# A change to a kernel

A Trainium2 kernel in Tile. Each change is traced through the code before it is run; then its result is given, and at the end why.

## The inputs

From the reference program:

~~~python
kernel_name = 'mk_gnn_resnorm_d1_gnn_r8_42d599'
_drawn_inputs = setup_inputs
def setup_inputs(seed: int=0):
    np.random.seed(seed)
    _w = jnp.asarray
    def _rec_inputs():
        import jax
        import jax.numpy as jnp
        _gk = jax.random.key(seed)
        x = -0.000202 + 1 * jax.random.normal(jax.random.fold_in(_gk, 1), (6250, 128), jnp.float32)
        src = jax.random.randint(jax.random.fold_in(_gk, 2), (100000,), 0, 6250, jnp.int32)
        dst = jnp.minimum((6250 * jax.random.uniform(jax.random.fold_in(_gk, 3), (100000,)) ** 2.0).astype(jnp.int32), 49999)
        _o = jnp.argsort(dst, stable=True)
        src = src[_o]
        dst = dst[_o]
        return (x, src, dst)
    x, src, dst = _rec_inputs()
    def _L0_gnn_setup():
        import jax, jax.numpy as jnp
        import numpy as np
        N_NODES = 6250
        N_EDGES = 100000
        NODE_DIM = 128
        HIDDEN = 256
        def _glorot(key, shape):
            fan_in, fan_out = (shape[0], shape[1])
            lim = np.sqrt(6.0 / (fan_in + fan_out)).astype(np.float32)
            return jax.random.uniform(key, shape, jnp.float32, -lim, lim)
        key = jax.random.key(seed)
        ks = jax.random.split(key, 12)
        node_features = jax.random.normal(ks[0], (N_NODES, NODE_DIM), jnp.float32)
        edge_index = jax.random.randint(ks[1], (2, N_EDGES), 0, N_NODES, jnp.int64)
        return {'node_features': node_features, 'edge_index': edge_index, 'Wm1': _glorot(ks[2], (2 * NODE_DIM, HIDDEN)), 'bm1': jnp.zeros((HIDDEN,), jnp.float32), 'Wm2': _glorot(ks[3], (HIDDEN, HIDDEN)), 'bm2': jnp.zeros((HIDDEN,), jnp.float32), 'Wm3': _glorot(ks[4], (HIDDEN, NODE_DIM)), 'bm3': jnp.zeros((NODE_DIM,), jnp.float32), 'Wn1': _glorot(ks[5], (2 * NODE_DIM, HIDDEN)), 'bn1': jnp.zeros((HIDDEN,), jnp.float32), 'Wn2': _glorot(ks[6], (HIDDEN, NODE_DIM)), 'bn2': jnp.zeros((NODE_DIM,), jnp.float32)}
    _L0_gnn_all = _L0_gnn_setup()
    _L0_gnn_in = {k: v for k, v in _L0_gnn_all.items() if k in ('Wm1', 'bm1', 'Wm2', 'bm2', 'Wm3', 'bm3', 'Wn1', 'bn1', 'Wn2', 'bn2')}
    del _L0_gnn_all
    return {'x': x, 'src': src, 'dst': dst, 'L0_gnn_Wm1': _L0_gnn_in['Wm1'], 'L0_gnn_bm1': _L0_gnn_in['bm1'], 'L0_gnn_Wm2': _L0_gnn_in['Wm2'], 'L0_gnn_bm2': _L0_gnn_in['bm2'], 'L0_gnn_Wm3': _L0_gnn_in['Wm3'], 'L0_gnn_bm3': _L0_gnn_in['bm3'], 'L0_gnn_Wn1': _L0_gnn_in['Wn1'], 'L0_gnn_bn1': _L0_gnn_in['bn1'], 'L0_gnn_Wn2': _L0_gnn_in['Wn2'], 'L0_gnn_bn2': _L0_gnn_in['bn2']}
def setup_inputs(seed=0):
    import zlib
    import numpy as np
    out = dict(_drawn_inputs(seed))
    spreads = {'L0_gnn_bm1': (0.0, 0.79),
     'L0_gnn_bm2': (0.0, 0.382),
     'L0_gnn_bm3': (0.0, 0.382),
     'L0_gnn_bn1': (0.0, 0.1),
     'L0_gnn_bn2': (0.0, 0.1)}
    factors = {}
    for name, (base, spread) in spreads.items():
        noise = np.random.default_rng([zlib.crc32(name.encode()), seed]).standard_normal(out[name].shape)
        drawn = base * np.exp(spread * noise) if base else spread * noise
        out[name] = jnp.asarray(drawn.astype(out[name].dtype))
    for name, factor in factors.items():
        out[name] = (out[name] * factor).astype(out[name].dtype)
    return out
~~~

## The kernel

This version passes the check below. Parts that the changes do not touch are left out, as marked.

~~~python
import math
from contextlib import ExitStack
import concourse.bass as bass
import concourse.tile as tile
from concourse import mybir
from concourse.bass import ds
from concourse.masks import make_identity
from concourse._compat import with_exitstack
F32 = mybir.dt.float32
BF16 = mybir.dt.bfloat16
I32 = mybir.dt.int32
AF = mybir.ActivationFunctionType
ALU = mybir.AluOpType
AX = mybir.AxisListType
ENG = mybir.EngineType
PSUM = bass.MemoryType.PSUM
DRAM = bass.MemoryType.DRAM
P = 128
EPS = 1e-5
NONE = 16384
WN = 32
WB = 21
LATE = 6
QUADS = 42 - LATE
HALVES = 54 - LATE
PAIRS = 80 - LATE
XS = 1
B_FIRST = 4
B_EARLY = 8
B_FROM = 10
# ... lines 31 to 48 left out
):
    nc = tc.nc
    N, D = x.shape
    E = src.shape[0]
    H = wm1.shape[1]
    HC = H // P
    GT = 4
    GE = GT * P
    HE = 2 * P
    NG = -(-E // GE)
    NGF = E // GE
    LAST = E - NGF * GE
    LT = -(-LAST // P)
    NT = -(-N // P)
    NTF = N // P
    NPAD = NT * P
    NQ = 2 * WN
    R = NG // 2
# ... lines 67 to 71 left out
    NACC = N + WN
    LE = LATE * 2 * GE
    GL = NG - 2 * LATE
    assert (E - LE) % 16 == 0 and GL % 4 == 0
    REGIONS = ((0, QUADS, GT), (QUADS, PAIRS, 2), (PAIRS, R - LATE, 1), (R - LATE, R - 2, GT), (R - 2, R, 2))
# ... lines 77 to 81 left out
    const = ctx.enter_context(tc.tile_pool(name="const", bufs=1))
    dram = ctx.enter_context(tc.tile_pool(name="dram", bufs=1, space=DRAM))
    srcT = const.tile([P, NG, GT], I32, name="srcT")
    srcX = const.tile([P, 2 * XS, GT], I32, name="srcX")
    srcP = const.tile([P, 4, GT], I32, name="srcP")
    dloc = const.tile([P, NG, GT], F32, name="dloc")
    starts_i = const.tile([WN + 1, NG * GT], I32, name="starts_i")
    tilei, uniti = starts_i[0:1], starts_i[WN:WN + 1]
    morei = const.tile([1, NG], I32, name="morei")
    again_i = const.tile([1, 1], I32, name="again_i")
    RT = 2 * GT
    least = const.tile([R, RT], F32, name="least")
    ints = const.tile([R, RT + 2], I32, name="ints")
    x_sb = const.tile([P, NT, D], F32, name="x_sb")
    xT = const.tile([P, NT * P], F32, name="xT")
    acc = const.tile([P, HC + 1, NACC], F32, name="acc")
    atab = dram.tile([NT * P, H], F32, name="atab")
    btab = dram.tile([NPAD, 3, H], BF16, name="btab")
    reltab = dram.tile([2, NG, HE], BF16, name="reltab")
    dpad = dram.tile([NG * GE], I32, name="dpad")
    basetab = dram.tile([NG * GT], F32, name="basetab")
    idle = const.tile([P, HE], BF16, name="idle")
    nc.vector.memset(idle, 0.0)
    ident = const.tile([P, P], F32, name="ident")
    make_identity(nc, ident)
    iota_n = const.tile([P, 1, WN], F32, name="iota_n")
    nc.gpsimd.iota(iota_n, pattern=[[0, 1], [1, WN]], base=0, channel_multiplier=0,
                   allow_small_or_imprecise_dtypes=True)
    iota_b = const.tile([P, 1, WN], F32, name="iota_b")
    nc.vector.tensor_copy(iota_b, iota_n)
    nc.vector.memset(iota_b[:, :, WB:], 4.0 * NONE)
    row_i = const.tile([P, 1], I32, name="row_i")
    nc.gpsimd.iota(row_i, pattern=[[0, 1]], base=0, channel_multiplier=1)
    in_pairs = const.tile([R, 1], F32, name="in_pairs")
    in_quads = const.tile([R, 1], F32, name="in_quads")
    in_halves = const.tile([R, 1], F32, name="in_halves")
    late = const.tile([R, 1], F32, name="late")
# ... lines 119 to 123 left out
    NB = 2 * P
    pieces = [(max(n0, WN), min(n0 + NB, N)) for n0 in range(0, N, NB)] + [(0, WN)]
    def due_row(n1):
        u = math.sqrt(n1 / N)
        return math.ceil((u + 5.5 * math.sqrt(u * (1 - u) / E)) * E / (2 * GE))
    assert due_row(WN) > LATE
    due = [min(due_row(n1), R) - LATE for _, n1 in pieces[:-1]] + [R]
    ended = const.tile([R, 1], F32, name="ended")
    nc.vector.memset(ended, 0.0)
    made = const.tile([R, 1], F32, name="made")
    nc.vector.tensor_scalar(made, row_i[:R], float(P), float(-P - WB - 1), op0=ALU.mult, op1=ALU.add)
    nc.vector.tensor_scalar(made, made, float(B_FIRST * P - WB - 1), float(N - 1), op0=ALU.max, op1=ALU.min)
    p_i = const.tile([P, 1], I32, name="p_i")
# ... lines 137 to 140 left out
    iota_p = const.tile([P, 1], F32, name="iota_p")
    past = const.tile([P, 1], F32, name="past")
# ... lines 143 to 145 left out
    row_of = const.tile([P, 1], F32, name="row_of")
# ... lines 147 to 152 left out
    eps = const.tile([P, 1], F32, name="eps")
    nc.vector.memset(eps, EPS)
    zero = const.tile([P, 1], F32, name="zero")
    nc.vector.memset(zero, 0.0)
    def load_rows(eng, t, edges):
        row = 2 * GE
        last = (E - LE) // row
        for r0, r1, e in ((0, last // 16 * 16, LE), (last // 16 * 16, last, LE + last // 16 * 16 * row), (R - LATE, R, 0)):
            eng.dma_start(t[r0:r1, :], edges[e:e + (r1 - r0) * row].rearrange("(r e) -> r e", e=row))
        eng.dma_start(t[last:last + 1, :E - LE - last * row], edges[LE + last * row:].rearrange("(r e) -> r e", r=1))
        assert last + 1 == R - LATE and 64 <= last
    w1 = const.tile([P, 2, H], F32, name="w1")
    w2 = const.tile([P, HC, H], F32, name="w2")
    w3 = const.tile([P, HC, D], F32, name="w3")
    b1 = const.tile([P, HC], F32, name="b1")
    b2 = const.tile([P, HC], F32, name="b2")
    nb2 = const.tile([P, 1, H], F32, name="nb2")
    b3 = const.tile([P, 1], F32, name="b3")
    b23 = const.tile([P, 1], F32, name="b23")
    bu1 = const.tile([P, HC], F32, name="bu1")
    wu1 = const.tile([P, 2, H], F32, name="wu1")
    wu2 = const.tile([P, HC, D], F32, name="wu2")
    bu2 = const.tile([P, 1, D], F32, name="bu2")
    x_flat = x_sb.rearrange("p t d -> p (t d)")
    NH = GT * (H + 1)
    h2s = [x_flat[:, k * NH:(k + 1) * NH].rearrange("p (j h) -> p j h", j=GT) for k in range(4)]
    SPARE = 4 * NH
# ... lines 180 to 183 left out
    def node_part(k, at, n):
        at = SPARE + k % 2 * 4 * NB + at * NB
        return x_flat[:, at:at + n * NB]
    acc_flat = acc.rearrange("p c n -> p (c n)")
    def scratch(at, n, p=P):
        return acc_flat[:p, at:at + n]
# ... lines 190 to 192 left out
    AT = 2 * NACC
    dst_f = scratch(AT + 5 * 2 * GE, 2 * GE, R).rearrange("r (s e) -> r s e", s=2)
    BT = 2 * GE * (XS + 1)
# ... lines 196 to 202 left out
        terms = bt[:, i:i + m]
# ... lines 204 to 212 left out
    def b_terms(t0, pbt, bt, rest):
        for last in (False, True):
            b_term(t0, pbt, bt, rest, last)
    def row_of_table(ap, n, k):
        return ap[:, :n * k].rearrange("o (r k) -> o r k", k=k)
    def first_rows():
        with nc.allow_non_contiguous_dma(reason="a few numbers a row"):
            nc.sync.dma_start(row_of_table(tilei, R, RT), ints[:, :RT])
    def more_rows():
        with nc.allow_non_contiguous_dma(reason="a few numbers a row"):
            u = 0
            for r0, r1, n in REGIONS:
                k = RT // n
                nc.sync.dma_start(row_of_table(uniti[:, u:], r1 - r0, k), ints[r0:r1, 0:RT:n])
                u += (r1 - r0) * k
            assert u == units
            nc.sync.dma_start(row_of_table(morei, R, 2), ints[:, RT:])
            nc.sync.dma_start(basetab.rearrange("(r k) -> r k", k=RT), least)
    edge = ExitStack()
    ld = edge.enter_context(tc.tile_pool(name="ld", bufs=4, side="right"))
    halves = [slice(h * NQ, (h + 1) * NQ) for h in range(2)]
    def places(q):
        rb = ld.tile([P, 4, HE], BF16, name="places", bufs=2)
        for h, half in enumerate(halves):
            rows = reltab[h, 4 * q:4 * q + 4].rearrange("(o g) e -> o g e", o=1)
            nc.sync.dma_start(rb[half], rows.to_broadcast([NQ, 4, HE]))
        return rb
    with tc.tile_pool(name="prep", bufs=1) as prep, tc.tile_pool(name="pp", bufs=3, space=PSUM) as pp, tc.tile_pool(
        name="pb", bufs=5, space=PSUM
    ) as pb:
        src_i, dst_i = (scratch(AT + k * 2 * GE, 2 * GE, R).bitcast(I32) for k in range(2))
        real, src_f, rel = (scratch(AT + k * 2 * GE, 2 * GE, R) for k in (2, 3, 4))
        assert AT + 6 * 2 * GE <= 3 * NACC
        tail = (E - LE) % (2 * GE)
        HEAD = 2 * XS * GT
        src_h = prep.tile([HEAD, P], I32, name="src_h")
        src_hf = prep.tile([HEAD, P], F32, name="src_hf")
        nc.vector.memset(src_i[64:, tail:], 0)
        nc.vector.memset(dst_i[64:, tail:], NONE)
        with tc.high_priority():
            nc.scalar.dma_start(w1, wm1.rearrange("(k p) h -> p k h", p=P))
            xb = x[:NTF * P, :].rearrange("(b p i) d -> p b i d", p=P, i=4)
            for i0 in (0, 2):
# ... lines 256 to 259 left out
            for n in (4, 8, 8, 8, 8, 8):
# ... lines 261 to 264 left out
                if t == 16:
                    load_rows(nc.sync, dst_i, dst)
                elif t == 32:
                    load_rows(nc.sync, src_i, src)
            assert t == NTF
            nc.sync.dma_start(x_sb[:N - NTF * P, NTF, :], x[NTF * P:, :])
        with nc.allow_non_contiguous_dma(reason="a bias, one value a partition"):
            nc.scalar.dma_start(b1, bm1.rearrange("(c p) -> p c", p=P))
        nc.sync.dma_start(nb2[:, 0, :], bm2.rearrange("(o h) -> o h", o=1).to_broadcast([P, H]))
        nc.sync.dma_start(w2, wm2.rearrange("(k p) h -> p k h", p=P))
        nc.vector.memset(xT[:, N:], 0.0)
        most = prep.tile([R, RT], F32, name="most")
        span_i = prep.tile([R, RT], I32, name="span_i")
        more = prep.tile([R, 2, RT], F32, name="more")
        offs = prep.tile([R, 2, RT], F32, name="offs")
        first_of = prep.tile([R, RT], F32, name="first_of")
        worst = prep.tile([R, 2, 2], F32, name="worst")
        def by_tile(ap):
            return ap.rearrange("r (k e) -> r k e", e=P)
        def index_work():
            nc.vector.tensor_reduce(least, by_tile(dst_i), AX.X, ALU.min)
            nc.vector.tensor_scalar(least, least, made, None, op0=ALU.min)
            yield
            nc.vector.scalar_tensor_tensor(real, dst_i, float(N), dst_i, op0=ALU.is_lt, op1=ALU.mult)
            yield
            nc.vector.tensor_reduce(most, by_tile(real), AX.X, ALU.max)
            yield
            nc.vector.tensor_tensor(most, most, least, op=ALU.max)
            nc.vector.tensor_sub(most, most, least)
            nc.vector.tensor_scalar(span_i, most, 5.0, 0.0, op0=ALU.subtract, op1=ALU.max)
            nc.vector.tensor_scalar(span_i, span_i, 4, None, op0=ALU.logical_shift_right)
            nc.vector.tensor_copy(more[:, 0], span_i)
            pair, quad = offs[:, 0], offs[:, 1]
# ... lines 298 to 301 left out
            nc.vector.tensor_tensor(quad.rearrange("r (k o) -> r k o", o=GT), first,
                                    first[:, :, :1].to_broadcast([R, 2, GT]), op=ALU.subtract)
            nc.vector.tensor_sub(quad, quad, pair)
            nc.vector.tensor_scalar(quad, quad, in_quads, None, op0=ALU.mult)
            nc.vector.scalar_tensor_tensor(quad, pair, in_pairs, quad, op0=ALU.mult, op1=ALU.add)
            nc.vector.tensor_scalar(pair, pair, in_halves, None, op0=ALU.mult)
            nc.vector.tensor_sub(first_of, least, pair)
            yield
            nc.vector.tensor_tensor(by_tile(rel.bitcast(BF16)[:, :2 * GE]), by_tile(dst_i),
                                    first_of.rearrange("r (k o) -> r k o", o=1).to_broadcast([R, RT, P]),
                                    op=ALU.subtract)
            nc.sync.dma_start(reltab.rearrange("h (r s) e -> r s h e", s=2),
                              rel.bitcast(BF16)[:, :2 * GE].rearrange("r (s h e) -> r s h e", s=2, h=2))
            yield
            for s in range(2):
                nc.vector.tensor_copy(src_f[:, s * GE:(s + 1) * GE].rearrange("r (u h e) -> r u h e", u=GT, h=2),
                                      src_i[:, s * GE:(s + 1) * GE].rearrange("r (h u e) -> r u h e", h=2, u=GT))
            yield
            over = more[:, 1]
            nc.vector.tensor_add(over, most, quad)
            nc.vector.tensor_add(first_of, most, pair)
            nc.vector.scalar_tensor_tensor(over, over, float(WB - WN), first_of, op0=ALU.add, op1=ALU.max)
            nc.vector.tensor_scalar(over, over, float(WB - 1), None, op0=ALU.subtract)
            nc.vector.scalar_tensor_tensor(over, quad, -1.0, over, op0=ALU.mult, op1=ALU.max)
            nc.vector.scalar_tensor_tensor(over, pair, -1.0, over, op0=ALU.mult, op1=ALU.max)
            nc.vector.tensor_scalar(first_of, least, ended, -1.0, op0=ALU.subtract, op1=ALU.mult)
            nc.vector.tensor_tensor(over, over, first_of, op=ALU.max)
            nc.vector.scalar_tensor_tensor(first_of, most, 1.0 - WN, least, op0=ALU.add, op1=ALU.add)
            nc.vector.scalar_tensor_tensor(over, first_of, late, over, op0=ALU.mult, op1=ALU.max)
            nc.vector.tensor_reduce(worst, more.rearrange("r t (s j) -> r t s j", s=2), AX.X, ALU.max)
            nc.vector.tensor_scalar(worst[:, 1], worst[:, 1], 0.0, 1.0, op0=ALU.max, op1=ALU.min)
            nc.vector.tensor_copy(ints[:, :RT], least)
            nc.vector.scalar_tensor_tensor(ints[:, RT:], worst[:, 0], 1.0, worst[:, 1], op0=ALU.add, op1=ALU.mult)
# ... lines 335 to 347 left out
        BLOCKS = -(-NT // 4)
        a_rows = [scratch(NACC + k * GT * H, GT * H).rearrange("p (i h) -> p i h", i=GT) for k in range(NACC // (GT * H))]
        def heads():
            ph = pp.tile([P, HEAD], F32, name="ph", tag="pp")
            nc.tensor.transpose(ph, src_hf, ident[:HEAD, :HEAD])
            nc.vector.tensor_copy(srcX.rearrange("p g j -> p (g j)"), ph)
            for g in range(2 * XS):
                for j in range(GT):
                    nc.gpsimd.indirect_dma_start(
                        out=x_rows[g][:, j, :], out_offset=None, in_=x[:, :],
                        in_offset=bass.IndirectOffsetOnAxis(ap=srcX[:, g, j:j + 1], axis=0))
        def products(t0, m, k):
            pbt = pb.tile([P, 2, H], F32, name="pbt")
            for a in range(m):
                nc.tensor.matmul(pbt[:, a, :], xT[:, (t0 + a) * P:(t0 + a + 1) * P], w1[:, k, :],
                                 start=True, stop=True)
            return pbt
        def a_table(t0, copy, rows):
            m = min(2, NT - t0)
            copy(rows[:, t0 % 4:t0 % 4 + m], products(t0, m, 0)[:, :m])
        def a_store(t0, rows):
            m = min(4, NT - t0)
            nc.sync.dma_start(atab[t0 * P:(t0 + m) * P, :].rearrange("(p i) h -> p i h", p=P), rows[:, :m])
        def turn(t0):
            m = min(4, NT - t0)
            pt = pp.tile([P, 4, P], F32, name="pt", tag="pp")
            for i in range(m):
                n = min(P, N - (t0 + i) * P)
                nc.tensor.transpose(pt[:, i, :n], x_sb[:n, t0 + i, :], ident[:n, :n])
            w = min(m * P, N - t0 * P)
            cut = 2 * P if t0 == 0 else w
            for copy, a, b in ((nc.scalar.copy, 0, cut), (nc.vector.tensor_copy, cut, w)):
                if a < b:
                    copy(xT[:, t0 * P + a:t0 * P + b], pt.rearrange("p i n -> p (i n)")[:, a:b])
        def source_columns(s):
            ps = pp.tile([P, GT, R], F32, name="ps", tag="pp")
            for j in range(GT):
                nc.tensor.transpose(ps[:, j, :], src_f[:, s * GE + j * P:s * GE + (j + 1) * P], ident[:R, :R])
            nc.vector.tensor_copy(srcT.rearrange("p (r s) j -> p s j r", s=2)[:, s], ps)
        def x_turn(g):
            px, xt = pp.tile([P, GT * P], F32, name="px", tag="pp"), x_turned[g % 2]
            for j in range(GT):
                nc.tensor.transpose(px[:, j * P:(j + 1) * P], x_rows[g][:, j, :], ident)
            (nc.vector.tensor_copy if g % 2 else nc.scalar.copy)(xt, px)
            return xt
        busy = pp.tile([P, 2, HE], F32, name="busy", tag="pp")
# ... lines 394 to 397 left out
        for k in range(4):
            nc.tensor.matmul(busy[:, k % 2], idle[:, :P], idle, start=True, stop=True)
        work = index_work()
        early = []
        for i in range(BLOCKS):
            tiles = range(4 * i, min(4 * i + 4, NT), 2)
            rows = a_rows[i % len(a_rows)]
            for n, t0 in enumerate(tiles):
                if n == (i == 0) and i + 1 < BLOCKS:
                    turn(4 * i + 4)
                a_table(t0, nc.vector.tensor_copy if n else nc.scalar.copy, rows)
            for _ in range(0 if i < 1 else 1):
                next(work, None)
            a_store(4 * i, rows)
            if i == BLOCKS - 5:
                first_rows()
            if BLOCKS - 4 <= i < BLOCKS - 2:
                source_columns(i - BLOCKS + 4)
            if BLOCKS - 7 <= i < BLOCKS - 5:
                t0, rest = (0, b_more) if i == BLOCKS - 7 else (2, b_last)
                early.append((t0, products(t0, 2, 1), b_first, rest))
                b_term(*early[-1], False)
            if i == BLOCKS - 5:
                first_places = places(0)
                for parts in early:
                    b_term(*parts, True)
        for _ in work:
            pass
        assert XS == 1 and B_FIRST == 4 and B_EARLY == 8
        xts = {g: x_turn(g) for g in range(2 * XS)}
        nc.vector.tensor_scalar(nb2, nb2, -1.0, None, op0=ALU.mult)
    def late_loads():
        nc.sync.dma_start(w3, wm3.rearrange("(k p) h -> p k h", p=P))
        nc.sync.dma_start(wu1, wn1.rearrange("(k p) h -> p k h", p=P))
        with nc.allow_non_contiguous_dma(reason="a bias, one value a partition"):
            nc.sync.dma_start(b2, bm2.rearrange("(c p) -> p c", p=P))
            nc.sync.dma_start(b3, bm3.rearrange("(c p) -> p c", p=P))
            nc.sync.dma_start(bu1, bn1.rearrange("(c p) -> p c", p=P))
        nc.sync.dma_start(wu2, wn2.rearrange("(k p) h -> p k h", p=P))
    with edge, tc.tile_pool(name="wk", bufs=2) as wk, tc.tile_pool(name="banks", bufs=8, space=PSUM) as banks:
        h2s.append(wk.tile([P, GT, H + 1], F32, name="h2_more", bufs=1))
        for t in h2s:
            nc.vector.memset(t[:, :, H:], 1.0)
        def bank():
            return banks.tile([P, 2, H], F32, name="bank")
        def flat_bank():
            return bank().rearrange("p t h -> p (t h)")
        def gather(idx):
            ag = ld.tile([P, GT, H], F32, name="rows")
            for j in range(GT):
                nc.gpsimd.indirect_dma_start(
                    out=ag[:, j, :], out_offset=None, in_=atab[:, :],
                    in_offset=bass.IndirectOffsetOnAxis(ap=idx[:, j:j + 1], axis=0))
            return ag
        def fetch(firsts, nk):
            bw = ld.tile([P, 2, H], BF16, name="terms", bufs=6)
            for j in range(0, len(firsts), 2 // nk):
                terms = btab[ds(firsts[j], WB + 1)].rearrange("n c h -> (n c) h")
                nc.sync.dma_start(bw[halves[j // 2], j % 2, :], terms[:NQ])
            return bw
        def hot_rows(rb):
            oht = wk.tile([P, 2, HE], BF16, name="oht")
            nc.vector.tensor_scalar(oht, rb, iota_p, None, op0=ALU.is_equal)
            return oht
        def hot_nodes(dl, ng, iota):
            oh = wk.tile([P, 2, GT, WN], F32, name="oh", bufs=6)
            nc.vector.tensor_tensor(oh[:, :ng].rearrange("p g j n -> p (g j) n"),
                                    iota.to_broadcast([P, ng * GT, WN]),
                                    dl.rearrange("p (j o) -> p j o", o=1).to_broadcast([P, ng * GT, WN]),
                                    op=ALU.is_equal)
            return oh
        def open_layer(ag, nt, xt=None):
            nh = nt // 2
            ph = [bank() for _ in range(nh)]
            for c in range(HC):
                if xt is not None:
                    for h in range(nh):
                        nc.tensor.matmul(ph[h][:, c, :], w1[:, 0, c * P:(c + 1) * P], xt[:, h * HE:(h + 1) * HE],
                                         start=(c == 0), stop=False, skip_group_check=True)
                    continue
                for u in range(GT):
                    for h in range(nh):
                        nc.tensor.matmul(ph[h][:, c, u * NQ:(u + 1) * NQ], ag[halves[h], u, c * P:(c + 1) * P],
                                         ident[halves[h], halves[h]], is_transpose=True,
                                         start=(c == 0 and u == 0), stop=False, skip_group_check=True)
            return ph
        def first_layer(ag, bw, oht, nt, nk, ph=None):
            nh = nt // 2
            if ph is None:
                ph = open_layer(ag, nt)
            n = HE // nk
            for c in range(HC):
                for k in range(nk):
                    for h in range(nh):
                        nc.tensor.matmul(ph[h][:, c, k * n:(k + 1) * n], bw[halves[h], k, c * P:(c + 1) * P],
                                         oht[halves[h], k * n:(k + 1) * n], start=False, stop=True,
                                         skip_group_check=True)
            h1 = wk.tile([P, HC, GE], F32, name="h1", bufs=3)
            for h in range(nh):
                for c in range(HC):
                    nc.scalar.activation(h1[:, c, h * HE:(h + 1) * HE], ph[h][:, c, :], AF.Relu, bias=b1[:, c:c + 1])
            return h1
        def second_layer(h1, h2, nt):
            for j0 in range(0, nt, 2):
                ph2 = bank()
                for j in range(j0, j0 + 2):
                    for c in range(HC):
                        nc.tensor.matmul(ph2[:, j - j0, :], h1[:, c, j * P:(j + 1) * P],
                                         w2[:, c, :], start=(c == 0), stop=(c == HC - 1))
                nc.vector.tensor_tensor(h2[:, j0:j0 + 2, :H], ph2, nb2.to_broadcast([P, 2, H]), op=ALU.max)
                if j0 == 0:
                    add_some()
        def sums(banks):
            pgs = []
            for windows in banks:
                pg = flat_bank()
                for t in range(max(map(len, windows))):
                    for w, tiles in enumerate(windows):
                        oh, h2 = tiles[t]
                        nc.tensor.matmul(pg[w * WN:(w + 1) * WN, :H + 1], oh, h2, start=(t == 0),
                                         stop=(t == len(tiles) - 1), skip_group_check=True)
                pgs.append(pg)
            return pgs
        def part_of(pgs, nts):
            part = wk.tile([P, 2, H + 1], F32, name="part", bufs=1)
            for i, (pg, nt) in enumerate(zip(pgs, nts)):
                nc.scalar.copy(part[:nt * WN, i], pg[:nt * WN, :H + 1])
            return part
        def turned(part, nts):
            pts = [flat_bank()[:, :2 * (HC + 1) * NQ].rearrange("p (g c q) -> p g c q", g=2, q=NQ) for _ in range(2)]
            for i, nt in enumerate(nts):
                for c in range(HC + 1):
                    for h in range(nt // 2):
                        rows = (part[halves[h], i, c * P:(c + 1) * P] if c < HC
                                else part[halves[h], i, H:].to_broadcast([NQ, P]))
                        nc.tensor.matmul(pts[h][:, i, c, :], rows, ident[halves[h], halves[h]], is_transpose=True,
                                         start=True, stop=True, skip_group_check=True)
            return pts
        adds = []
        def add_up(pts, firsts, nts):
            for h in range(2):
                for i in range(len(nts)):
                    for j in range(2 * h, min(2 * h + 2, nts[i])):
                        k = j % 2 * WN
                        adds.append((acc[:, :, ds(firsts[i][j], WN)], pts[h][:, i, :, k:k + WN]))
        def add_some(n=GT):
            for window, pt in adds[:n]:
                nc.vector.tensor_add(window, window, pt)
            del adds[:n]
        def load_bases(ap, n, engine):
            _, firsts = nc.values_load_multi_w_load_instructions(
                ap[:, :n], engines=(engine,), min_val=0, max_val=N - 1,
                skip_runtime_bounds_check_because="the least of a window's destinations, or that "
                "and further windows, held to the nodes")
            return list(firsts)
        NP = NG // 2
        NTS = [LT if g == GL - 1 else GT for g in range(NG)]
        st = {}
        def nk_of(g):
            return 1 if g < 2 * HALVES or g >= GL else 2
        def make_hot(p):
            ohts[p] = hot_rows(rels[p // 2][:, 2 * (p % 2):2 * (p % 2) + 2])
            make_nodes(p)
        def make_nodes(p):
            ohs[p] = hot_nodes(dloc[:, 2 * p:2 * p + 2, :].rearrange("p g j -> p (g j)"), 2, iota_n)
        def units_of(g):
            q, n = g // 2, wide_of[g]
            tiles = [(ohs[q][:, g % 2, j, :], h2s[g % len(h2s)][:, j, :]) for j in range(NTS[g])]
            return [tiles[j:j + n] for j in range(0, NTS[g], n)]
        PIECE = -(-NACC // 8)
        clears = [acc[:, c, k * PIECE:min((k + 1) * PIECE, NACC)] for c in reversed(range(HC + 1)) for k in range(8)]
        def clear(n):
            for k in range(n):
                if k % 2:
                    nc.scalar.copy(clears[0], zero.to_broadcast(list(clears[0].shape)))
                else:
                    nc.vector.memset(clears[0], 0.0)
                clears.pop(0)
        def shape_of(k):
            n0, n1 = pieces[k]
            n = 1 if n1 == N or n1 - n0 == WN else 2
            return n1 - n0, n, (n1 - n0) // n
        def strided(ap, k):
            w, n, r = shape_of(k)
            return ap.rearrange("p (n i) -> p i n", i=n)
        def x_of(k):
            n0, n1 = pieces[k]
            if n1 == N:
                return xT[:, n0:n1]
            at = n0 // (2 * NB) * 2 * NB
            part = slice((n0 - at) // 4, (n1 - at) // 4)
            if n1 - n0 == WN:
                return xT[:, at:at + 2 * NB].rearrange("p (q n) -> p q n", q=4)[:, :, part]
            return xT[:, at:at + 2 * NB].rearrange("p (j i n) -> p i j n", j=2, i=2)[:, :, :, part]
        def rows_of(tab, k):
            n0, n1 = pieces[k]
            return tab[n0:n1, :].rearrange("(p i) d -> p i d", i=shape_of(k)[1])
        def node_stage(k, apart):
            n0, n1 = pieces[k]
            w, n, r = shape_of(k)
            xr = wk.tile([P, 2, D], F32, name="xr")
# ... lines 599 to 627 left out
            for c in range(HC):
                nc.scalar.activation(u[:, c, :w], put[:, c, :w], AF.Relu, bias=bu1[:, c:c + 1])
            yield
            pot = flat_bank().rearrange("p (i d) -> p i d", d=D)
            for i in range(n):
                for c in range(HC):
                    nc.tensor.matmul(pot[:r, i, :], u[:, c, i * r:(i + 1) * r], wu2[:, c, :],
                                     start=(i == 0 and c == 0), stop=(c == HC - 1), skip_group_check=True)
            y = wk.tile([P, 2, D], F32, name="y")
            nc.vector.tensor_add(y[:r, :n], xr[:r, :n], pot[:r, :n])
            stats = wk.tile([P, 2, 6], F32, name="stats")
            mv = wk.tile([P, 2, 2], F32, name="mv")
# ... lines 640 to 642 left out
            sd = wk.tile([P, 2], F32, name="sd")
            nc.scalar.activation(sd[:r, :n], mv[:r, :n, 1], AF.Sqrt, bias=eps[:r])
            if apart:
                yield
            rs = wk.tile([P, 2], F32, name="rs")
            nc.vector.reciprocal(rs[:r, :n], sd[:r, :n])
            sh = wk.tile([P, 2], F32, name="sh")
            nc.vector.scalar_tensor_tensor(sh[:r, :n], mv[:r, :n, 0], -1.0, rs[:r, :n], op0=ALU.mult, op1=ALU.mult)
            for i in range(n):
                nc.scalar.activation(y[:r, i, :], y[:r, i, :], AF.Identity, bias=sh[:r, i:i + 1], scale=rs[:r, i:i + 1])
            yield
            nc.sync.dma_start(rows_of(out, k), y[:r, :n, :])
        def sources(g):
            return srcP[:, g % 4, :] if g > 4 and g % 2 else srcT[:, g, :]
        def pace(g):
            return srcP[:, g % 4, :], srcT[:, g, :]
        ohs, ohts, rels, jobs = {}, {}, {}, {}
        for r0, r1, n in REGIONS:
            m = GT if n == GT or n == 2 and r1 == PAIRS else 2
            for g in range(2 * r0, 2 * r1, m):
                jobs[g + m] = [range(k, k + min(n, m)) for k in range(g, g + m, n)]
        jobs[NG], jobs[NG + 1] = [[NG - 2]], [[NG - 1]]
        B_STEPS = B_FROM + 2 * (NT - B_EARLY) + 2
        added = {g: at + (3 if at < NG else 1) for at, gs in jobs.items() for k in gs for g in k}
        begins, step = {}, B_STEPS
        for k, r in enumerate(due):
            step = max(step, max(added[g] for g in range(min(2 * r, NG))))
            begins[step] = k
            step += 2
        assert max(begins) < NG + 7
        nodes, terms, rows = [], {}, {}
        def turn_sums(turning, at):
            if turning:
                part, gs, nws = turning
                firsts = [load_bases(uniti[0:1, unit_at[k]:unit_at[k] + n], n, ENG.DVE) for k, n in zip(gs, nws)]
                add_up(turned(part, nws), firsts, nws)
                if at > NG:
                    add_some(len(adds))
        def late_weights():
            late_loads()
            none = wk.tile([16, (NG * GE - E) // 16], I32, name="none", bufs=1)
            nc.vector.memset(none, NONE)
            for to, rows in ((dpad[E - LE:GL * GE], none), (dpad[:E - LE], dst[LE:]), (dpad[GL * GE:], dst[:LE])):
                nc.sync.dma_start(to.rearrange("(p e) -> p e", p=16),
                                  rows if rows is none else rows.rearrange("(p e) -> p e", p=16))
            nc.sync.dma_start(bu2[:, 0, :], bn2.rearrange("(o h) -> o h", o=1).to_broadcast([P, D]))
        def made_weights():
            most_more = wk.tile([1, 1], F32, name="most_more", bufs=1)
            nc.vector.tensor_reduce(most_more, morei, AX.X, ALU.max)
            nc.vector.tensor_scalar(again_i, most_more, 1.0, None, op0=ALU.min)
            pb3 = bank().rearrange("p t h -> p (t h)")[:, :1]
            for c in range(HC):
                nc.tensor.matmul(pb3, w3[:, c, :], b2[:, c:c + 1], start=(c == 0), stop=(c == HC - 1))
            nc.vector.tensor_add(b23, b3, pb3)
        turning = None
        rels[0] = first_places
        next_four = []
        def first_step():
            xts[0] = open_layer(None, NTS[0], xts[0])
            ohts[0] = hot_rows(rels[0][:, :2])
            for h in range(2):
                pd = flat_bank()[:, :GT * R].rearrange("p (j r) -> p j r", j=GT)
                for j in range(GT):
                    nc.tensor.transpose(pd[:, j, :], dst_f[:, h, j * P:(j + 1) * P], ident[:R, :R])
                nc.scalar.copy(dloc.rearrange("p (r s) j -> p s j r", s=2)[:, h], pd)
            make_nodes(0)
            for t0, rest in zip(range(B_FIRST, B_EARLY, 2), (b_more, b_last)):
                pbt = bank()
                for a in range(2):
                    nc.tensor.matmul(pbt[:, a, :], xT[:, (t0 + a) * P:(t0 + a + 1) * P], w1[:, 1, :],
                                     start=True, stop=True)
                next_four.append((t0, pbt, b_next, rest))
        def next_rows():
            for last in (False, True):
                for parts in next_four:
                    b_term(*parts, last)
        def node_step(k):
            if k in begins:
                nodes.append(node_stage(begins[k], begins[k] + 2 < len(pieces)))
            nodes[:] = [stage for stage in nodes if next(stage, nodes) is not nodes]
        def job_of(k, turning):
            if k in jobs:
                gs = jobs.pop(k)
                units_now = [[w for i in ks for w in units_of(i)] for ks in gs]
                nws = [len(u) for u in units_now]
                pgs = sums(units_now)
                turning = turn_sums(turning, k)
                turning = part_of(pgs, nws), [ks[0] for ks in gs], nws
            return turning
        for g in range(-4, NG + 14, 2):
            for i in range(g + 4, min(g + 6, NG)):
                terms[i] = fetch(load_bases(tilei[0:1, i * GT:(i + 1) * GT], NTS[i], ENG.SP), nk_of(i))
            if g < -2:
                continue
            if (g + 2) % 4 == 0 and g + 6 < NG:
                rels[(g + 6) // 4] = places((g + 6) // 4)
            if g < 0:
                continue
            if g >= NG:
                turning = turn_sums(turning, g)
            if g == 0:
                first_step()
            for k in (g, g + 1):
                if 1 <= k < NG:
                    xts[k] = open_layer(rows.pop(k, None), NTS[k], xts.get(k))
            for k in (g, g + 1):
                if k < NG:
                    s = st[k] = {}
                    s["h1"] = first_layer(None, terms.pop(k), ohts[k // 2][:, k % 2], NTS[k], nk_of(k), xts.pop(k))
                    if k == 0:
                        next_rows()
                    if k == 2:
                        nc.scalar.copy(*pace(5))
                    if 2 * XS <= k + 2 < NG:
                        rows[k + 2] = gather(sources(k + 2))
            if g + 2 < NG:
                make_hot(g // 2 + 1)
            if g < NG:
                turning = turn_sums(turning, g)
            for k in (g, g + 1):
                if k > NG + 1:
                    turning = turn_sums(turning, k)
                if 0 <= k - 1 < NG:
                    second_layer(st.pop(k - 1)["h1"], h2s[(k - 1) % len(h2s)], NTS[k - 1])
                if k < NG:
                    node_step(k)
                else:
                    turning = job_of(k, turning)
                if k % 2 == 0 and 2 <= k and k + 5 < NG:
                    nc.vector.tensor_copy(*pace(k + 5))
                if k >= NG:
# ... lines 774 to 780 left out
            t0 = B_EARLY + (g - B_FROM) // 2
            if g >= B_FROM and (g - B_FROM) % 4 == 0 and t0 < NT:
                pbt = bank()
                for a in range(min(2, NT - t0)):
                    nc.tensor.matmul(pbt[:, a, :], xT[:, (t0 + a) * P:(t0 + a + 1) * P], w1[:, 1, :],
                                     start=True, stop=True)
                b_terms(t0, pbt, b_rows, b_rest)
            if g == 18:
# ... lines 789 to 791 left out
            if g == NG + 2:
                with tc.high_priority():
                    again = nc.values_load(
                        again_i[0:1, 0:1], min_val=0, max_val=1,
                        skip_runtime_bounds_check_because="0 or 1, by its computation")
        assert not st and not adds and not jobs and not turning and not clears and not xts and not terms and not rows
        assert not nodes
        turns.close()
        order.close()
        dpad_row = dpad.rearrange("(o e) -> o e", o=1)
        with tc.If(again > 0, preferred_fallthrough_block=True, label="again"):
            with tc.For_i(0, NG, 1) as g:
# ... lines 804 to 806 left out
                dcol = wk.tile([P, GT], I32, name="dcol", bufs=1)
                bcol = wk.tile([P, GT], F32, name="bcol", bufs=1)
                dl = wk.tile([P, GT], F32, name="dl", bufs=1)
                db = wk.tile([P, HE], I32, name="db", bufs=1)
                with nc.allow_non_contiguous_dma(reason="a destination a partition"):
                    nc.sync.dma_start(dcol, dpad[ds(g * GE, GE)].rearrange("(j p) -> p j", p=P))
                for h, half in enumerate(halves):
                    nc.sync.dma_start(db[half], dpad_row[:, ds(g * GE + h * HE, HE)].to_broadcast([NQ, HE]))
                nc.sync.dma_start(bcol, basetab.rearrange("(o t) -> o t", o=1)[:, ds(g * GT, GT)].to_broadcast([P, GT]))
                nc.vector.tensor_sub(dl, dcol, bcol)
                with tc.For_i(0, more, 1):
                    idx = wk.tile([P, GT], I32, name="idx")
                    nc.vector.tensor_copy(idx, srcT[:, ds(g, 1), :].rearrange("p o j -> p (o j)"))
                    pbc = wk.tile([P, 2], F32, name="pbc")
                    for h, half in enumerate(halves):
                        nc.vector.tensor_scalar(pbc[half], bcol[half, 2 * h:2 * h + 2], iota_p[half], None, op0=ALU.add)
                    ti = wk.tile([1, GT], I32, name="ti")
                    nc.vector.tensor_scalar_min(ti, tilei[0:1, ds(g * GT, GT)], float(N - 1))
                    ag, bw = gather(idx), fetch(load_bases(ti, GT, ENG.SP), 2)
                    oht = wk.tile([P, 2, HE], BF16, name="oht")
                    for k in range(2):
                        nc.vector.tensor_scalar(oht[:, 0, k * P:(k + 1) * P], db[:, k * P:(k + 1) * P], pbc[:, k:k + 1],
                                                None, op0=ALU.is_equal)
                    oh = hot_nodes(dl, 1, iota_b)
                    h1 = first_layer(ag, bw, oht[:, 0], GT, 2)
                    second_layer(h1, h2s[0], GT)
                    part = part_of(sums([[[(oh[:, 0, j, :], h2s[0][:, j, :])] for j in range(GT)]]), [GT])
                    add_up(turned(part, [GT]), [load_bases(ti, GT, ENG.DVE)], [GT])
                    add_some()
                    for t, by in ((tilei[0:1, ds(g * GT, GT)], float(WB)), (bcol, float(WB)), (dl, -float(WB))):
                        nc.vector.tensor_scalar(t, t, by, None, op0=ALU.add)
            for k in range(len(pieces)):
                for _ in node_stage(k, False):
                    pass
_INS = ['x', 'src', 'dst', 'L0_gnn_Wm1', 'L0_gnn_bm1', 'L0_gnn_Wm2', 'L0_gnn_bm2', 'L0_gnn_Wm3',
        'L0_gnn_bm3', 'L0_gnn_Wn1', 'L0_gnn_bn1', 'L0_gnn_Wn2', 'L0_gnn_bn2']
_OUTS = [((6250, 128), 'float32')]
def kernel(**inputs):
    import numpy as _np
    import concourse.bacc as _bacc
    import concourse.tile as _tile
    from concourse import mybir as _mybir
    from concourse.bass_utils import run_bass_kernel_spmd as _run
    nc = _bacc.Bacc("TRN2", target_bir_lowering=False, num_devices=1)
    arrays, args = {}, []
    for name in _INS:
        a = _np.ascontiguousarray(inputs[name])
        arrays[f"in_{name}_dram"] = a
        args.append(nc.dram_tensor(f"in_{name}_dram", a.shape, _mybir.dt.from_np(a.dtype), kind="ExternalInput").ap())
    for i, (shape, dtype) in enumerate(_OUTS):
        dt = _mybir.dt.from_np(_np.dtype(dtype))
        args.append(nc.dram_tensor(f"out_{i}_dram", shape, dt, kind="ExternalOutput").ap())
# ... lines 859 to 864 left out
~~~

## The check

Each version is built for the chip and then run in the instruction-level simulator with its race detector on. The run must end, and the outputs must be finite and agree with the reference within bounds. A version can fail by a data race, a semaphore race, a deadlock, NaN or inf, wrong values, a read of memory that it has not written, or a refusal by the build. The simulator fills memory that was never written with NaN and refuses most reads of bytes that still belong to an earlier tile. Tile gives a tile its slot at its first write; tiles of one tag take their slots in the order in which the code first writes them, while other ready work may be reordered; a deadlock over slots is found when the kernel is built. The race detector takes semaphore waits and drains, with what follows from them, as order. Queue order serves between TensorE's matmuls and transposes, except in the row-tile case below; on another engine it does not order a compute instruction's write after an earlier compute instruction's read, whatever the distance. It also counts as data races, when nothing orders them, two engines on one PSUM bank and 32-partition quadrant, reads included; two matmuls from different row tiles of one tiling mode into one bank and quadrant; and two Pool instructions in which different Q7 cores both read or both write the same 16 partitions, the cores being counted from each operand's start partition. A wait on an engine's compute instruction covers its earlier compute instructions. Most reads of SBUF or PSUM bytes last written under another tensor's name are refused, padding included.

## Change 1, to the kernel above

~~~diff
--- before.py
+++ after.py
@@ -481,6 +481,20 @@
                                          ident[halves[h], halves[h]], is_transpose=True,
                                          start=(c == 0 and u == 0), stop=False, skip_group_check=True)
             return ph
+        def open_two(ags, nts):
+            phs = [[bank() for _ in range(nt // 2)] for nt in nts]
+            for c in range(HC):
+                for u in range(GT):
+                    for turn in range(2):
+                        for i, ag in enumerate(ags):
+                            for h in range(nts[i] // 2):
+                                k = (turn + i) % 2
+                                q = slice(h * NQ + k * WN, h * NQ + (k + 1) * WN)
+                                nc.tensor.matmul(phs[i][h][:, c, u * NQ + k * WN:u * NQ + (k + 1) * WN],
+                                                 ag[q, u, c * P:(c + 1) * P], ident[q, q], is_transpose=True,
+                                                 start=(c == 0 and u == 0 and turn == 0), stop=False,
+                                                 skip_group_check=True)
+            return phs
         def first_layer(ag, bw, oht, nt, nk, ph=None):
             nh = nt // 2
             if ph is None:
@@ -742,9 +756,11 @@
                 turning = turn_sums(turning, g)
             if g == 0:
                 first_step()
-            for k in (g, g + 1):
-                if 1 <= k < NG:
-                    xts[k] = open_layer(rows.pop(k, None), NTS[k], xts.get(k))
+            if g == 0:
+                xts[1] = open_layer(None, NTS[1], xts[1])
+            elif g < NG:
+                both = (g, g + 1)
+                xts.update(zip(both, open_two([rows.pop(k) for k in both], [NTS[k] for k in both])))
             for k in (g, g + 1):
                 if k < NG:
                     s = st[k] = {}
~~~

### Trace

1. The diff, hunk by hunk.
- Hunk 1 adds `open_two(ags, nts)`. It takes `nt // 2` tiles of tag `bank` (PSUM, `[P, 2, H]` fp32, 2 KiB, one bank each) per group. It writes them with transposing matmuls whose operands `ag[q, u, ...]` and `ident[q, q]` span `WN` = 32 partitions; each output is 128 partitions by 32 columns. In `open_layer` the operands span `NQ` = 64. `start` is set at `c == 0 and u == 0 and turn == 0`. A local name `turn` is bound.
- Hunk 2 replaces the `open_layer` calls of the main loop: g = 0 keeps `open_layer(None, NTS[1], xts[1])`; each even g from 2 to NG - 2 calls `open_two` on `rows.pop(g)` and `rows.pop(g + 1)` (tag `rows`, 4 slots).

2. Numbers. E = 100000, GE = 512, NG = 196, NGF = 195, LAST = 160, LT = 2, GL = 196 - 12 = 184. `NTS` is 4 except `NTS[183]` = 2. HC = 2, GT = 4, NQ = 64, WN = 32. For g = 2 the call takes four banks: phs[0][0], phs[0][1], phs[1][0], phs[1][1]. For g = 182 it takes 2 + 1 = 3.

3. Does `rows.pop(k)` without a default find its key? `rows[k + 2] = gather(sources(k + 2))` runs when `2 * XS <= k + 2 < NG`. At g = 0 it makes rows[2] and rows[3], popped at g = 2. At g = 192 it makes rows[194] and rows[195], popped at g = 194. Every key exists. `xts[0]` and `xts[1]` come from `x_turn` and are handled at g = 0 as before. The loop variable `turn` is local to `open_two`, so the outer function `turn(t0)` keeps its binding.

4. The matmuls for g = 2, c = 0, u = 0, in issue order, with `k = (turn + i) % 2` and `q = slice(h * NQ + k * WN, ...)`:
- turn 0, i 0, h 0: k 0, partitions 0-31, into phs[0][0], columns 0:32, start.
- turn 0, i 0, h 1: k 0, partitions 64-95, into phs[0][1], columns 0:32, start.
- turn 0, i 1, h 0: k 1, partitions 32-63, into phs[1][0], columns 32:64, start.
- turn 0, i 1, h 1: k 1, partitions 96-127, into phs[1][1], columns 32:64, start.
- turn 1, i 0, h 0: k 1, partitions 32-63, into phs[0][0], columns 32:64.
- turn 1, i 0, h 1: k 1, partitions 96-127, into phs[0][1].
- turn 1, i 1, h 0: k 0, partitions 0-31, into phs[1][0], columns 0:32.
- turn 1, i 1, h 1: k 0, partitions 64-95, into phs[1][1].
At u = 1 the pattern repeats on columns 64:128. The last trip, c = 1, u = 3, fills `[:, 1, 192:256]`.

5. Are the operands legal? Both `ag[q, ...]` and `ident[q, q]` start at partition 0, 32, 64 or 96 and share that start. The Trainium skill, page "TensorE: Matmul & The Clock Gate", gives tile positions at 0/32/64/96, the row taken from the operands' start partition and the column from the output's. The output starts at partition 0 of PSUM, fp32, 128 bytes per partition inside one bank. The operands are fp32 in SBUF, readable by TensorE. These meet the stated rules.

6. Are the values the same? Column `u * NQ + k * WN + j` receives gathered row `h * NQ + k * WN + j`, the same mapping as `u * NQ + j'` from row `h * NQ + j'` in `open_layer`. All 512 columns of each bank are written once. Each bank receives exactly one `start=True`, its first write at turn 0: all four (i, h) pairs occur there. That write clears the bits of the whole bank on four quadrants, since the output spans 128 partitions. The later writes find their bits clear and overwrite, and as fp32 transposes they set them. `first_layer` then adds with `start=False`. The arithmetic, taken in program order, is unchanged.

7. Who wrote the bytes read? `gather` writes `ag[:, j, :]` for j = 0..3 on all 128 partitions, under the tile `rows`. `make_identity(nc, ident)` writes `ident`. For group 183 only h = 0 is read, partitions 0-63, which are written. No unwritten byte is read.

8. Do two row tiles meet in one bank? In `open_layer`, the transposes write bank `ph[h]` only from `halves[h]`: one 64-row tile per bank. In `open_two`, bank phs[0][0] is written by the first matmul from row tile 0-31 and by the fifth from row tile 32-63. Both are 32-row, 128-column tiles, one tiling mode. Both outputs cover partitions 0-127, all four quadrants. The columns differ, 0:32 against 32:64, but the Trainium skill, page "PSUM — Partial Sum Buffer", says different row tiles cannot access one bank at once and software must synchronise them; two such writes into one bank and quadrant raised the collision error in measurement.

9. What stands between the first and the fifth matmul? Three matmuls into other banks, all on TensorE. The check does not take queue order across row tiles as order; it needs a semaphore wait or a drain. The new function contains neither. Tile gives two TensorE instructions on one tile queue order only. Could a wait arrive through another engine? The fifth reads `rows` of group 2 and `ident`, whose writers precede the first matmul. No other engine touches phs[0][0] until the `nc.scalar.activation` in `first_layer`, which follows all of these writes. So nothing that waits on the first matmul lies before the fifth. The fifth also shares row tile 32-63 with the third, so it follows the third, yet that does not order it behind the first under the check's rule. The pair is unordered; each bank carries 16 such alternating writes per call.

10. The step to `first_layer`. Its matmuls use `bw[halves[h], ...]` and `oht[halves[h], ...]`, 64-row tiles, into the same banks after 32-row tiles. That is another tiling mode, outside the wording of the row-tile rule, and it comes later than step 9 in any case.

11. Slots. Before, `xts[g]` and `xts[g + 1]` were both opened before either `first_layer`, so four banks of the eight were live. The first writes now fall in the order phs[0][0], phs[0][1], phs[1][0], phs[1][1], the same order. Both `rows` tiles are needed at the third matmul; they were gathered in the previous step into a tag of 4 slots, and for their slots the next two gathers wait only on matmuls of earlier steps. No cycle forms. No space grows. The waits that went with the removed calls, on gathers and bank release, attach to the new matmuls. `b_term` and `node_stage`, which also use `bank`, are partly left out and are not judged.

12. Weighing. Keys, operands, coverage, written-bits and slots close in steps 3, 5, 6, 7 and 11, so the build should succeed. The fault of steps 8 and 9 holds on every schedule and is met at g = 2, at the fifth matmul of the first `open_two`: row tile 32-63 into phs[0][0] after row tile 0-31. The forecast is a data race, a PSUM bank conflict between row tiles.

Verdict before the run: it fails with a data race (chance of passing: 6 in 100).

### Result

The version failed with a data race.

~~~text
PsumBankConflict: PSUM bank conflict (core 0): PE WRITE(bank_762) and the earlier PE WRITE(bank_762) both use PSUM bank 0, partitions 0-31, and nothing orders them: the earlier instruction is PE instruction #200 and engine PE is only synchronized with PE instructions through #183. PSUM collision: two Tensor Engine matmuls from different row tiles (stationary operands at SBUF partitions 0 and 32, tiling mode 32x128) write the same PSUM bank quadrant (partitions 0-127 and 0-127) without ordering. The PE array runs different row tiles of one tiling mode concurrently; on trn2 this is NRT error 1004 (PSUM_COLLISION) at 4 or more fp32 columns per matmul and silently wrong sums at 1-2 columns.
Prior Instruction I-766 :  PE Matmult wait:S[DMASW0_49]>=32 out=[dt.float32@bank_762_set:[[512, 128], [1, 32]]] in=[dt.float32@ident_79_set:[[128, 32], [1, 32]], dt.float32@rows_669_set:[[1024, 32], [1, 128]]] start_tensor_calc=True stop_tensor_calc=False is_transpose=True tile_size=(32, 128) tile_position=(0, 0) 
Current Instruction I-770 :  PE Matmult out=[dt.float32@bank_762_set+32:[[512, 128], [1, 32]]] in=[dt.float32@ident_79_set+4128:[[128, 32], [1, 32]], dt.float32@rows_669_set+32768:[[1024, 32], [1, 128]]] start_tensor_calc=False stop_tensor_calc=False is_transpose=True tile_size=(32, 128) tile_position=(32, 0) 
~~~

## Why change 1 failed

Another version passed the same check. Against the failing version (the hunks that bear on the fault; 4 others are left out):

~~~diff
--- before.py
+++ after.py
@@ -466,50 +466,34 @@
                                     dl.rearrange("p (j o) -> p j o", o=1).to_broadcast([P, ng * GT, WN]),
                                     op=ALU.is_equal)
             return oh
-        def open_layer(ag, nt, xt=None):
-            nh = nt // 2
-            ph = [bank() for _ in range(nh)]
+        quarters = [slice(q * WN, (q + 1) * WN) for q in range(GT)]
+        def open_layers(ags, nts, xs=None):
+            ph = [bank().rearrange("p g (c e) -> p g c e", c=HC) for _ in range(max(nts))]
+            for i, nt in enumerate(nts):
+                for c in range(HC):
+                    if xs is not None:
+                        for q in range(nt):
+                            nc.tensor.matmul(ph[q][:, i, c], w1[:, 0, c * P:(c + 1) * P], xs[i][:, q * P:(q + 1) * P],
+                                             start=(i == 0 and c == 0), stop=False, skip_group_check=True)
+                        continue
+                    for u in range(GT):
+                        for q in range(nt):
+                            nc.tensor.matmul(ph[q][:, i, c, u * WN:(u + 1) * WN],
+                                             ags[i][quarters[q], u, c * P:(c + 1) * P],
+                                             ident[quarters[q], quarters[q]], is_transpose=True,
+                                             start=(i == 0 and c == 0 and u == 0), stop=False, skip_group_check=True)
+            return ph
+        def first_layer(ph, i, bw, oht, nt, nk):
             for c in range(HC):
-                if xt is not None:
-                    for h in range(nh):
-                        nc.tensor.matmul(ph[h][:, c, :], w1[:, 0, c * P:(c + 1) * P], xt[:, h * HE:(h + 1) * HE],
-                                         start=(c == 0), stop=False, skip_group_check=True)
-                    continue
-                for u in range(GT):
-                    for h in range(nh):
-                        nc.tensor.matmul(ph[h][:, c, u * NQ:(u + 1) * NQ], ag[halves[h], u, c * P:(c + 1) * P],
-                                         ident[halves[h], halves[h]], is_transpose=True,
-                                         start=(c == 0 and u == 0), stop=False, skip_group_check=True)
-            return ph
-        def open_two(ags, nts):
-            phs = [[bank() for _ in range(nt // 2)] for nt in nts]
-            for c in range(HC):
-                for u in range(GT):
-                    for turn in range(2):
-                        for i, ag in enumerate(ags):
-                            for h in range(nts[i] // 2):
-                                k = (turn + i) % 2
-                                q = slice(h * NQ + k * WN, h * NQ + (k + 1) * WN)
-                                nc.tensor.matmul(phs[i][h][:, c, u * NQ + k * WN:u * NQ + (k + 1) * WN],
-                                                 ag[q, u, c * P:(c + 1) * P], ident[q, q], is_transpose=True,
-                                                 start=(c == 0 and u == 0 and turn == 0), stop=False,
-                                                 skip_group_check=True)
-            return phs
-        def first_layer(ag, bw, oht, nt, nk, ph=None):
-            nh = nt // 2
-            if ph is None:
-                ph = open_layer(ag, nt)
-            n = HE // nk
-            for c in range(HC):
-                for k in range(nk):
-                    for h in range(nh):
-                        nc.tensor.matmul(ph[h][:, c, k * n:(k + 1) * n], bw[halves[h], k, c * P:(c + 1) * P],
-                                         oht[halves[h], k * n:(k + 1) * n], start=False, stop=True,
+                for k in range(2):
+                    for h in range(nt // 2):
+                        nc.tensor.matmul(ph[2 * h + k][:, i, c], bw[halves[h], k % nk, c * P:(c + 1) * P],
+                                         oht[halves[h], k * P:(k + 1) * P], start=False, stop=True,
                                          skip_group_check=True)
             h1 = wk.tile([P, HC, GE], F32, name="h1", bufs=3)
-            for h in range(nh):
+            for q in range(nt):
                 for c in range(HC):
-                    nc.scalar.activation(h1[:, c, h * HE:(h + 1) * HE], ph[h][:, c, :], AF.Relu, bias=b1[:, c:c + 1])
+                    nc.scalar.activation(h1[:, c, q * P:(q + 1) * P], ph[q][:, i, c], AF.Relu, bias=b1[:, c:c + 1])
             return h1
         def second_layer(h1, h2, nt):
             for j0 in range(0, nt, 2):
~~~

In `open_two`, `k = (turn + i) % 2` makes bank `phs[i][h]` take writes from two 32-row tiles. For i = 0, h = 0, turn 0 reads `ag[q, ...]` at partitions 0-31 into columns 0:32 (I-766, tile position (0, 0), start set). Turn 1 reads partitions 32-63 into columns 32:64 (I-770, position (32, 0), output offset +32, `ident` offset 4128 = 32·128 + 32). Both outputs span partitions 0-127 of bank_762. Three matmuls to other banks lie between them, and the message has PE synchronized only through PE instruction #183 while I-766 is #200, so only queue order links the pair.

The deciding rule, from the message and from the Trainium skill, page "PSUM — Partial Sum Buffer": different row tiles of one tiling mode must not write one bank and quadrant without synchronisation. In the passing kernel the transposes of `open_layer` fed `ph[h]` only from `halves[h]`.

The repair's `open_layers` gives each quarter its own bank: the 32-row transposes write `ph[q]` only from `quarters[q]`, both groups sharing it along `i`. `first_layer` writes `ph[2 * h + k]` from `halves[h]` alone. That is a cure, since no bank sees two row tiles of one mode.

A chip is at risk too: with 32 fp32 columns, overlap gives error 1004 by message and page; whether three intervening matmuls prevent overlap is not run.

The trace in hindsight. Steps 8 and 9 decided it: they named the first and fifth matmul of the first `open_two`, row tiles 0-31 and 32-63 into phs[0][0], the pair printed as I-766 and I-770. Step 9's statement that nothing waiting on the first matmul lies before the fifth is confirmed: I-770 shows no wait, and the message has PE synchronized only through PE instruction #183 while I-766 is #200. The result also confirms that the build accepts the 32-row operands (step 5) and finds no slot cycle (step 11). Step 10's change of tiling mode within a bank stands in the passing version, which the checker accepts; on a chip not run. Step 11 set aside the left-out `b_term` and `node_stage`.

To carry over. When a change narrows matmul operands to smaller partition slices, list for each PSUM bank the operand start partitions that write it. Two row tiles of one tiling mode into one bank and quadrant need a wait, an explicit drain, or a separate bank or quadrant; disjoint columns and a few matmuls in between do not order them.
